# Weight-split pipeline between ScalarE and VectorE done in half units, and the startup order of the first encode matmuls

A Trainium2 kernel in raw Bass, reviewed for correctness before it was run.

## The reference

~~~python
import numpy as np
import jax
import jax.numpy as jnp
def _softmax(x, axis=-1):
    return jax.nn.softmax(x, axis=axis)
def _gelu(x):
    return jax.nn.gelu(x, approximate=True)
def _silu(x):
    return jax.nn.silu(x)
def _sigmoid(x):
    return jax.nn.sigmoid(x)
def _layernorm(x, axis=-1, eps=1e-05):
    m = jnp.mean(x, axis=axis, keepdims=True)
    v = jnp.var(x, axis=axis, keepdims=True)
    return (x - m) / jnp.sqrt(v + eps)
def _scatter_add(tgt, idx, src, axis=0):
    return tgt.at[idx].add(src)
def _segment_sum(src, seg, n):
    return jax.ops.segment_sum(src, seg, n)
kernel_name = 'mk_rec_standalone_d1_rec_r8_5fa24f'
def setup_inputs(seed: int=0):
    np.random.seed(seed)
    _w = jnp.asarray
    def _rec_inputs():
        import jax
        import jax.numpy as jnp
        _rk = jax.random.key(seed)
        r_x = -0.000520686 + 1.00062 * jax.random.normal(jax.random.fold_in(_rk, 1), (2048, 2, 1024), jnp.float32)
        return r_x
    r_x = _rec_inputs()
    def _L0_rec_setup():
        import jax, jax.numpy as jnp
        import numpy as np
        B, L, D, F = (1024, 2, 1024, 4096)
        key = jax.random.key(seed)
        k1, k2, k3 = jax.random.split(key, 3)
        scale = 1.0 / np.sqrt(D)
        x = jax.random.normal(k1, (B, L, D), dtype=jnp.float32)
        W_enc = jax.random.normal(k2, (L, D, F), dtype=jnp.float32) * scale
        b_enc = jnp.zeros((F,), dtype=jnp.float32)
        W_dec = jax.random.normal(k3, (L, F, D), dtype=jnp.float32) * scale
        b_dec = jnp.zeros((L, D), dtype=jnp.float32)
        return {'x': x, 'W_enc': W_enc, 'b_enc': b_enc, 'W_dec': W_dec, 'b_dec': b_dec}
    _L0_rec_all = _L0_rec_setup()
    _L0_rec_in = {k: v for k, v in _L0_rec_all.items() if k in ('W_enc', 'b_enc', 'W_dec', 'b_dec')}
    del _L0_rec_all
    return {'r_x': r_x, 'L0_rec_W_enc': _L0_rec_in['W_enc'], 'L0_rec_b_enc': _L0_rec_in['b_enc'], 'L0_rec_W_dec': _L0_rec_in['W_dec'], 'L0_rec_b_dec': _L0_rec_in['b_dec']}
def reference(r_x, L0_rec_W_enc, L0_rec_b_enc, L0_rec_W_dec, L0_rec_b_dec):
    import jax
    import jax.numpy as jnp
    def _L0_rec_ref(x, W_enc, b_enc, W_dec, b_dec):
        import jax, jax.numpy as jnp
        import numpy as np
        B, L, D, F = (1024, 2, 1024, 4096)
        f = jax.nn.relu(jnp.einsum('bld,ldf->bf', x, W_enc) + b_enc)
        x_hat = jnp.einsum('bf,lfd->bld', f, W_dec) + b_dec
        return x_hat
    y = _L0_rec_ref(r_x, L0_rec_W_enc, L0_rec_b_enc, L0_rec_W_dec, L0_rec_b_dec)
    return y
_drawn_inputs = setup_inputs
def setup_inputs(seed=0):
    import zlib
    import numpy as np
    out = dict(_drawn_inputs(seed))
    spreads = {'L0_rec_b_enc': (0.0, 0.1), 'L0_rec_b_dec': (0.0, 0.1)}
    factors = {}
    for name, (base, spread) in spreads.items():
        noise = np.random.default_rng([zlib.crc32(name.encode()), seed]).standard_normal(out[name].shape)
        drawn = base * np.exp(spread * noise) if base else spread * noise
        out[name] = jnp.asarray(drawn.astype(out[name].dtype))
    for name, factor in factors.items():
        out[name] = (out[name] * factor).astype(out[name].dtype)
    return out
~~~

## The kernel before

This version passed the check below.

~~~python
from contextlib import ExitStack
import concourse.bass as bass
from concourse import mybir
P = 128
ROWS, LAYERS, WIDTH, F = 2048, 2, 1024, 4096
D = LAYERS * WIDTH
N = 512
BLOCKS = ROWS // N
ROW_TILES = N // P
K_TILES = D // P
GROUP = 8
GROUPS = F // P // GROUP
CHUNKS = D // N
UNIT = K_TILES * P
DEC_TILES = UNIT // N
X_TILES = UNIT // N
X_UNITS = K_TILES // X_TILES
PER_CHUNK = GROUP // DEC_TILES
ENC_UNITS = GROUP
DEC_UNITS = CHUNKS * PER_CHUNK
G_UNITS = ENC_UNITS + DEC_UNITS
B_UNITS = GROUPS * G_UNITS
RAW = 2
SLOTS = 2
LATENT_BANKS = 2
OUT_BANKS = ROW_TILES
FIRST = [(k, k + 1) for k in range(X_TILES)] + [(k, k + 2) for k in range(X_TILES, K_TILES, 2)]
QUARTERS = 4
def build(nc, xT, w_enc, b_enc, w_dec, b_dec, out):
    f32, f32r = mybir.dt.float32, mybir.dt.float32r
    ALU, ACT = mybir.AluOpType, mybir.ActivationFunctionType
    with ExitStack() as ctx:
        def sb(name, shape, dt=f32):
            return ctx.enter_context(nc.sbuf_tensor(name, shape, dt))
        def sem(name):
            return ctx.enter_context(nc.semaphore(name))
        x_hi = sb("x_hi", [P, K_TILES, N], f32r)
        x_lo = sb("x_lo", [P, K_TILES, N], f32r)
        f_hi = sb("f_hi", [P, GROUP, N], f32r)
        f_lo = sb("f_lo", [P, GROUP, N], f32r)
        w_hi = sb("w_hi", [P, SLOTS, UNIT], f32r)
        w_lo = sb("w_lo", [P, SLOTS, UNIT], f32r)
        w_raw = sb("w_raw", [P, RAW, UNIT])
        staging = sb("staging", [P, SLOTS, UNIT])
        x_raw, b_dec_rows = staging[:, 0, :], staging[:, 1, :]
        latent = sb("latent", [P, LATENT_BANKS, N])
        out_sum = sb("out_sum", [P, ROW_TILES, D])
        b_enc_cols = sb("b_enc_cols", [P, F // P])
        latent_ps = [ctx.enter_context(nc.psum_tensor(f"latent_ps{i}", [P, N], f32))
                     for i in range(LATENT_BANKS)]
        out_ps = [ctx.enter_context(nc.psum_tensor(f"out_ps{i}", [P, N], f32)) for i in range(OUT_BANKS)]
        w_first_loaded = [sem(f"w_first_loaded{i}") for i in range(len(FIRST))]
        x_first_loaded = [sem(f"x_first_loaded{i}") for i in range(len(FIRST))]
        w_loaded = [sem(f"w_loaded{i}") for i in range(RAW)]
        x_loaded = sem("x_loaded")
        b_enc_loaded = sem("b_enc_loaded")
        b_dec_loaded = sem("b_dec_loaded")
        out_stored = sem("out_stored")
        last_stored = sem("last_stored")
        first_hi_made = sem("first_hi_made")
        first_split = sem("first_split")
        w_hi_made = sem("w_hi_made")
        w_split = sem("w_split")
        x_hi_made = sem("x_hi_made")
        x_split = sem("x_split")
        quarters = sem("quarters")
        latent_made = sem("latent_made")
        latent_split = sem("latent_split")
        out_added = sem("out_added")
        out_free = sem("out_free")
        def unit(b, g, i):
            return b * B_UNITS + g * G_UNITS + i
        def raw_free(u):
            return u - RAW + 1
        def quarter_used(u, q):
            return u * QUARTERS + q + 1
        def unit_used(u):
            return quarter_used(u, QUARTERS - 1)
        def tiles_added(b, g, c):
            return ((b * GROUPS + g) * CHUNKS + c) * ROW_TILES + OUT_BANKS
        def x_part(buf, c):
            return buf[:, c * X_TILES:(c + 1) * X_TILES, :].rearrange("p k n -> p (k n)")
        def first_pieces():
            for n, (k, end) in enumerate(FIRST):
                w = slice(k * P, end * P)
                yield (w_hi[:, :, w], w_lo[:, :, w], staging[:, :, w],
                       w_enc[0:SLOTS, :, w].rearrange("t p n -> p t n"), w_first_loaded[n])
                c, x = k // X_TILES, slice(k % X_TILES * N, (k % X_TILES + end - k) * N)
                yield (x_part(x_hi, c)[:, x], x_part(x_lo, c)[:, x], out_sum[:, c, x],
                       xT[0, c, :, x], x_first_loaded[n])
        block = ctx.enter_context(nc.Block())
        @block.sync
        def _(sp):
            def load_pair(b, g, i, w, n, slots_new=False):
                for s in range(RAW):
                    if not slots_new:
                        sp.wait_ge(w_split, raw_free(unit(b, g, i + s)))
                    sp.dma_start(w_raw[:, s, :], w[g * GROUP + n * RAW + s, :, :],
                                 max_dma_last_dim=UNIT * 4).then_inc(w_loaded[s], 16)
            def load_group(b, g, after_first):
                with sp.Fori(after_first, ENC_UNITS // RAW) as n:
                    load_pair(b, g, n * RAW, w_enc, n)
                with sp.Fori(0, DEC_UNITS // RAW) as n:
                    load_pair(b, g, n * RAW + ENC_UNITS, w_dec, n)
            for _, _, raw, source, arrival in first_pieces():
                sp.dma_start(raw, source).then_inc(arrival, 16)
            load_pair(0, 0, RAW, w_enc, 1, slots_new=True)
            load_group(0, 0, 2)
            with sp.Fori(1, GROUPS) as g:
                load_group(0, g, 0)
            with sp.Fori(1, BLOCKS) as b:
                with sp.Fori(0, GROUPS) as g:
                    load_group(b, g, 0)
            for c in range(CHUNKS):
                for r in range(ROW_TILES):
                    sp.wait_ge(out_added, tiles_added(BLOCKS - 1, GROUPS - 1, c) + r + 1)
                    rows = slice((BLOCKS - 1) * N + r * P, (BLOCKS - 1) * N + (r + 1) * P)
                    cols = slice(c * N, (c + 1) * N)
                    sp.dma_start(out[rows, cols], out_sum[:, r, cols]).then_inc(last_stored, 16)
            sp.wait_ge(last_stored, 16 * CHUNKS * ROW_TILES)
        @block.gpsimd
        def _(pool):
            pool.sem_inc(out_free, 1)
            pool.wait_ge(w_split, 2 * SLOTS)
            pool.dma_start(b_dec_rows, b_dec.partition_broadcast(P)).then_inc(b_dec_loaded, 16)
            with pool.Fori(0, BLOCKS - 1) as b:
                rows = out[bass.ds(b * N, N), :].rearrange("(r p) d -> p r d", p=P)
                for c in range(CHUNKS):
                    cols = slice(c * N, (c + 1) * N)
                    pool.wait_ge(out_added, tiles_added(b, GROUPS - 1, c + 1))
                    pool.dma_start(rows[:, :, cols], out_sum[:, :, cols]).then_inc(out_stored, 16)
                pool.wait_ge(out_stored, b * (16 * CHUNKS) + 16 * CHUNKS)
                pool.sem_inc(out_free, 1)
        @block.scalar
        def _(act):
            def make_w_hi(b, g, i):
                s, r = i % SLOTS, i % RAW
                act.wait_ge(w_loaded[r], (unit(b, g, i) - r) * (16 // RAW))
                act.wait_ge(quarters, unit_used(unit(b, g, i) - SLOTS))
                act.activation(w_hi[:, s, :], w_raw[:, r, :], ACT.Copy).then_inc(w_hi_made, 1)
            def make_latent(b, g, i):
                s = i % LATENT_BANKS
                act.wait_ge(quarters, unit_used(unit(b, g, i)))
                act.wait_ge(latent_split, (b * GROUPS + g) * GROUP + i + 1)
                bias = b_enc_cols[:, bass.ds(g * GROUP + i, 1)]
                act.activation(latent[:, s, :], latent_ps[s][:, :], ACT.Relu, bias=bias)
                act.activation(f_hi[:, i, :], latent_ps[s][:, :], ACT.Relu, bias=bias)\
                    .then_inc(latent_made, 1)
            def load_x(b, c):
                if c > 0:
                    act.wait_ge(x_split, (b - 1) * X_UNITS + c)
                act.dma_start(x_raw, xT[b, c, :, :], max_dma_last_dim=UNIT * 4).then_inc(x_loaded, 16)
            def make_x_hi(b, c):
                act.wait_ge(x_loaded, (b - 1) * (16 * X_UNITS) + 16 * (c + 1))
                act.activation(x_part(x_hi, c), x_raw, ACT.Copy).then_inc(x_hi_made, 1)
            def group(b, g, prepare_x=False, ends=False):
                for i in range(G_UNITS):
                    if not (ends and i + SLOTS >= G_UNITS):
                        make_w_hi(b, g, i + SLOTS)
                    if i < ENC_UNITS:
                        make_latent(b, g, i)
                    if prepare_x:
                        c, odd = divmod(i - ENC_UNITS, PER_CHUNK)
                        if i == 0:
                            load_x(b + 1, 0)
                        elif c >= 0 and not odd:
                            make_x_hi(b + 1, c)
                        elif 0 <= c < X_UNITS - 1:
                            load_x(b + 1, c + 1)
            act.dma_start(b_enc_cols[:, :], b_enc[:, :]).then_inc(b_enc_loaded, 16)
            for hi, _, raw, _, arrival in first_pieces():
                act.wait_ge(arrival, 16)
                act.activation(hi, raw, ACT.Copy).then_inc(first_hi_made, 1)
            act.wait_ge(b_enc_loaded, 16)
            with act.Fori(0, BLOCKS - 1) as b:
                with act.Fori(0, GROUPS - 1) as g:
                    group(b, g)
                group(b, GROUPS - 1, prepare_x=True)
            with act.Fori(0, GROUPS - 1) as g:
                group(BLOCKS - 1, g)
            group(BLOCKS - 1, GROUPS - 1, ends=True)
        @block.vector
        def _(dve):
            def subtract(lo, raw, hi):
                return dve.tensor_tensor(lo, raw, hi.bitcast(f32), ALU.subtract)
            def make_w_lo(b, g, i):
                s, r = i % SLOTS, i % RAW
                dve.wait_ge(w_hi_made, unit(b, g, i) - SLOTS + 1)
                subtract(w_lo[:, s, :], w_raw[:, r, :], w_hi[:, s, :]).then_inc(w_split, 1)
            def split_latent(b, g, i):
                dve.wait_ge(latent_made, (b * GROUPS + g) * GROUP + i + 1)
                subtract(f_lo[:, i, :], latent[:, i % LATENT_BANKS, :], f_hi[:, i, :]).then_inc(latent_split, 1)
            def split_x(b, c):
                dve.wait_ge(x_hi_made, (b - 1) * X_UNITS + c + 1)
                subtract(x_part(x_lo, c), x_raw, x_part(x_hi, c)).then_inc(x_split, 1)
            def add_chunk(b, g, c, first):
                u = unit(b, g, ENC_UNITS + (c + 1) * PER_CHUNK - 1)
                cols = slice(c * N, (c + 1) * N)
                if first and c == 0:
                    dve.wait_ge(b_dec_loaded, 16)
                    dve.wait_ge(out_free, b + 1)
                for r in range(ROW_TILES):
                    dve.wait_ge(quarters, quarter_used(u, r))
                    onto = b_dec_rows[:, cols] if first else out_sum[:, r, cols]
                    dve.tensor_tensor(out_sum[:, r, cols], out_ps[r][:, :], onto, ALU.add)\
                        .then_inc(out_added, 1)
            def group(b, g, first=False, prepare_x=False, ends=False):
                for i in range(G_UNITS):
                    c, odd = divmod(i - ENC_UNITS, PER_CHUNK)
                    if c >= 0 and odd:
                        add_chunk(b, g, c, first)
                    if not (ends and i + SLOTS >= G_UNITS):
                        make_w_lo(b, g, i + SLOTS)
                    if i < ENC_UNITS:
                        split_latent(b, g, i)
                    elif prepare_x and not odd:
                        split_x(b + 1, c)
            dve.sem_inc(latent_split, LATENT_BANKS)
            dve.sem_inc(out_added, OUT_BANKS)
            for n, (hi, lo, raw, _, _) in enumerate(first_pieces()):
                dve.wait_ge(first_hi_made, n + 1)
                split = subtract(lo, raw, hi)
                if n % 2 == 1:
                    split.then_inc(first_split, 1)
                elif n == 2 * len(FIRST) - 2:
                    split.then_inc(w_split, SLOTS)
            with dve.Fori(0, BLOCKS - 1) as b:
                group(b, 0, first=True)
                with dve.Fori(1, GROUPS - 1) as g:
                    group(b, g)
                group(b, GROUPS - 1, prepare_x=True)
            group(BLOCKS - 1, 0, first=True)
            with dve.Fori(1, GROUPS - 1) as g:
                group(BLOCKS - 1, g)
            group(BLOCKS - 1, GROUPS - 1, ends=True)
        @block.tensor
        def _(pe):
            def products(ps, a_hi, a_lo, b_hi, b_lo, start, stop):
                pe.matmul(ps, a_hi, b_hi, start=start, stop=False)
                pe.matmul(ps, a_hi, b_lo, start=False, stop=False)
                return pe.matmul(ps, a_lo, b_hi, start=False, stop=stop)
            def encode_part(j, k_tiles):
                for k in k_tiles:
                    w = slice(k * P, (k + 1) * P)
                    last = products(latent_ps[j][:, :], w_hi[:, j, w], w_lo[:, j, w],
                                    x_hi[:, k, :], x_lo[:, k, :], k == 0, k == K_TILES - 1)
                return last
            def encode(b, g, i, j, first_block):
                pe.wait_ge(w_split, unit(b, g, i) + 1)
                if j == 0 and not first_block:
                    pe.wait_ge(x_split, b * X_UNITS)
                pe.wait_ge(latent_made, (b * GROUPS + g) * GROUP + i - LATENT_BANKS + 1)
                encode_part(j, range(K_TILES)).then_inc(quarters, QUARTERS)
            def decode(b, g, c, h):
                pe.wait_ge(w_split, unit(b, g, ENC_UNITS + c * PER_CHUNK + h) + 1)
                for r in range(ROW_TILES):
                    if h == 0:
                        pe.wait_ge(out_added, tiles_added(b, g, c) - OUT_BANKS + r + 1)
                    for t in range(DEC_TILES):
                        ft = h * DEC_TILES + t
                        if r == 0:
                            pe.wait_ge(latent_split, (b * GROUPS + g) * GROUP + ft + 1 + LATENT_BANKS)
                        w, rows = slice(t * N, (t + 1) * N), slice(r * P, (r + 1) * P)
                        last = products(out_ps[r][:, :], f_hi[:, ft, rows], f_lo[:, ft, rows],
                                        w_hi[:, h, w], w_lo[:, h, w], ft == 0, ft == GROUP - 1)
                    last.then_inc(quarters, 1)
            def group(b, g, after_first=0, first_block=False):
                with pe.Fori(after_first, ENC_UNITS // SLOTS) as n:
                    for j in range(SLOTS):
                        encode(b, g, n * SLOTS + j, j, first_block)
                with pe.Fori(0, CHUNKS) as c:
                    for h in range(PER_CHUNK):
                        decode(b, g, c, h)
            apart = len(FIRST) - 6
            order = [(n, j) for n in range(apart) for j in range(SLOTS)]
            order += [(n, j) for j in range(SLOTS) for n in range(apart, len(FIRST))]
            for n, j in order:
                pe.wait_ge(first_split, n + 1)
                last = encode_part(j, range(*FIRST[n]))
                if n == len(FIRST) - 1:
                    last.then_inc(quarters, QUARTERS)
            group(0, 0, after_first=1, first_block=True)
            with pe.Fori(1, GROUPS) as g:
                group(0, g, first_block=True)
            with pe.Fori(1, BLOCKS) as b:
                with pe.Fori(0, GROUPS) as g:
                    group(b, g)
def kernel(r_x, L0_rec_W_enc, L0_rec_b_enc, L0_rec_W_dec, L0_rec_b_dec):
    import numpy as np
    import concourse.bacc as bacc
    from concourse.bass_utils import run_bass_kernel_spmd
    def packed(a):
        return np.ascontiguousarray(a)
    x = np.asarray(r_x).reshape(BLOCKS, N, X_UNITS, X_TILES, P)
    we = np.asarray(L0_rec_W_enc).reshape(K_TILES, P, F // P, P)
    wd = np.asarray(L0_rec_W_dec).transpose(1, 0, 2).reshape(GROUPS, PER_CHUNK, DEC_TILES, P, CHUNKS, N)
    arrays = {
        "xT": packed(x.transpose(0, 2, 4, 3, 1)).reshape(BLOCKS, X_UNITS, P, UNIT),
        "w_enc": packed(we.transpose(2, 1, 0, 3)).reshape(GROUPS * ENC_UNITS, P, UNIT),
        "b_enc": packed(np.asarray(L0_rec_b_enc).reshape(F // P, P).T),
        "w_dec": packed(wd.transpose(0, 4, 1, 3, 2, 5)).reshape(GROUPS * DEC_UNITS, P, UNIT),
        "b_dec": packed(np.asarray(L0_rec_b_dec).reshape(D)),
    }
    nc = bacc.Bacc("TRN2", target_bir_lowering=False, num_devices=1)
    args = [nc.dram_tensor(name, a.shape, mybir.dt.from_np(a.dtype), kind="ExternalInput").ap()
            for name, a in arrays.items()]
    args.append(nc.dram_tensor("x_hat", [ROWS, D], mybir.dt.float32, kind="ExternalOutput").ap())
    build(nc, *args)
    got = run_bass_kernel_spmd(nc, [arrays], core_ids=[0])
    return got.results[0]["x_hat"].reshape(ROWS, LAYERS, WIDTH)
~~~

## The change

Each fp32 weight unit is split into a float32r high part (ScalarE copy) and a low part (VectorE subtraction) before three-term matmuls. The change does both steps in two 1024-column halves, with one `w_hi_made` increment per half, so VectorE can subtract the first half while ScalarE copies the second. `w_split` still rises once per unit, so the loader and TensorE are untouched. At startup, two more of the first pieces are used for both latent banks as they arrive, so TensorE has more work while later pieces load.

~~~diff
--- before.py
+++ after.py
@@ -136,9 +136,11 @@
             def make_w_hi(b, g, i):
                 s, r = i % SLOTS, i % RAW
                 act.wait_ge(w_loaded[r], (unit(b, g, i) - r) * (16 // RAW))
                 act.wait_ge(quarters, unit_used(unit(b, g, i) - SLOTS))
-                act.activation(w_hi[:, s, :], w_raw[:, r, :], ACT.Copy).then_inc(w_hi_made, 1)
+                for h in range(2):
+                    cols = slice(h * UNIT // 2, (h + 1) * UNIT // 2)
+                    act.activation(w_hi[:, s, cols], w_raw[:, r, cols], ACT.Copy).then_inc(w_hi_made, 1)
             def make_latent(b, g, i):
                 s = i % LATENT_BANKS
                 act.wait_ge(quarters, unit_used(unit(b, g, i)))
                 act.wait_ge(latent_split, (b * GROUPS + g) * GROUP + i + 1)
@@ -184,10 +186,13 @@
             def subtract(lo, raw, hi):
                 return dve.tensor_tensor(lo, raw, hi.bitcast(f32), ALU.subtract)
             def make_w_lo(b, g, i):
                 s, r = i % SLOTS, i % RAW
-                dve.wait_ge(w_hi_made, unit(b, g, i) - SLOTS + 1)
-                subtract(w_lo[:, s, :], w_raw[:, r, :], w_hi[:, s, :]).then_inc(w_split, 1)
+                for h in range(2):
+                    cols = slice(h * UNIT // 2, (h + 1) * UNIT // 2)
+                    dve.wait_ge(w_hi_made, 2 * (unit(b, g, i) - SLOTS) + h + 1)
+                    last = subtract(w_lo[:, s, cols], w_raw[:, r, cols], w_hi[:, s, cols])
+                last.then_inc(w_split, 1)
             def split_latent(b, g, i):
                 dve.wait_ge(latent_made, (b * GROUPS + g) * GROUP + i + 1)
                 subtract(f_lo[:, i, :], latent[:, i % LATENT_BANKS, :], f_hi[:, i, :]).then_inc(latent_split, 1)
             def split_x(b, c):
@@ -270,9 +275,9 @@
                         encode(b, g, n * SLOTS + j, j, first_block)
                 with pe.Fori(0, CHUNKS) as c:
                     for h in range(PER_CHUNK):
                         decode(b, g, c, h)
-            apart = len(FIRST) - 6
+            apart = len(FIRST) - 4
             order = [(n, j) for n in range(apart) for j in range(SLOTS)]
             order += [(n, j) for j in range(SLOTS) for n in range(apart, len(FIRST))]
             for n, j in order:
                 pe.wait_ge(first_split, n + 1)
~~~

## The check

The check is the build for the chip, then a run in the instruction-level simulator with its race detector on. The run must end, and the outputs must be finite and agree with the reference within bounds. The ways it can end:

A. it passes
B. a data race: two accesses to the same memory (SBUF, PSUM or DRAM) that nothing orders, a PSUM bank conflict among them
C. a semaphore race: a wait that different increments can meet, or an increment or clear that is not ordered with a wait and can change what the wait sees
D. deadlock or hang: instructions wait on each other for ever, whether the build finds the cycle, the simulator stops, or the run times out
E. NaN or inf turns up in an output or on the way
F. wrong values: finite, but they differ from the reference by more than the check allows
G. a read of memory that was never written or still holds another tile's data, or an access out of bounds
H. the build refuses the kernel: no space, an operand or instruction that the hardware rules do not allow, or a check of the builder such as low-precision accumulation
I. the chip stops the program with an error

## The review, before the run

**Counts on `w_hi_made`.** Units 0 and 1 come from the first pieces and never touch this semaphore. ScalarE's first `make_w_hi` is for unit 2, and every later unit up to 255 follows once, because `ends` drops the last two. After half `h` of unit u the value is 2(u − 2) + h + 1. VectorE waits for `2 * (unit(b, g, i) - SLOTS) + h + 1`.
- Unit 2 waits for 1 and 2, unit 3 for 3 and 4, unit 255 for 507 and 508. The total is 254 × 2 = 508, so no wait is unreachable or early.
- At a group boundary, i = 17 in group g gives the same number as i = 1 in group g + 1, and no unit repeats.
- Only ScalarE increments this semaphore and only `make_w_lo` waits on it, so no stale wait in the old unit scale remains.

**Counts on `w_split`.** The first pieces add `SLOTS` = 2. `last.then_inc(w_split, 1)` sits after the `h` loop, so each unit adds one. After unit u the value is u + 1, which is what TensorE's `unit(b, g, i) + 1` and the loader's `raw_free(u)` = u − 1 expect. The `b_dec` load's wait for 4 still means unit 3.

**The first-half subtraction carries no increment.** TensorE reads both halves of `w_lo` on the strength of the second half's increment. VectorE runs in order, and the version that passed relies on the same form: the first `w` pieces have no `first_split` increment, and the following `x` piece signals for both. `make_latent` does likewise on ScalarE, with `latent` written before the signalled `f_hi`.

**Reuse of `w_raw`.** The loader overwrites a slot once `w_split` shows unit u − 2 split. That follows the second subtraction, which follows ScalarE's second copy through `w_hi_made`. Both readers of both halves are finished.

**Reuse of `w_hi` and `w_lo`.** ScalarE waits `unit_used(unit(b, g, i) - SLOTS)` on `quarters` before either half. VectorE writes `w_lo` only after a `w_hi_made` increment that follows that wait, so TensorE's reads of unit u − 2 are ordered before both.

**New overlap.** ScalarE may write columns 1024–2047 of `w_hi` while VectorE reads columns 0–1023. The bytes are disjoint, since `h * UNIT // 2` gives 0 and 1024. The first pieces already overlapped disjoint columns of this tensor.

**Startup order.** `FIRST` has 10 entries, so `apart` goes from 4 to 6. Pieces 0–5 run for both j, then 6–9 for j = 0, then for j = 1. Each bank still sees k = 0 to 15 once and in order, with `start` at k = 0 and `stop` at k = 15. Piece 9 adds 4 to `quarters` for each j. `first_split` reaches 10, and waits for lower values pass.

**PSUM.** Each output is 512 fp32 columns. The Trainium skill's page "PSUM — Partial Sum Buffer" puts that at one bank and limits a start flag's clearing to its own bank. The two latent banks can therefore interleave, as four pieces already did.

**Deadlock.** Each engine keeps its unit order, and the halves add only a forward ScalarE-to-VectorE edge. ScalarE's first `quarters` wait, for 4, is met by j = 0, which needs only the first pieces.

**Space, shapes and numerics.** No buffer is added; SBUF stays near 196 KiB per partition. Both halves are dense and carry the same elementwise arithmetic and dtypes. All operands start at partition 0.

**Least trusted place.** The wait expression has an integer on the left of a loop expression (`2 * (...)`), where earlier code put the multiplier on the right. Integer-plus-expression was already used (`group(BLOCKS - 1, g)`), so a reflected product is very likely supported. It also adds one register expression per unit to VectorE's unrolled body.

Chances: A 94%, B 1.5%, C 0.5%, D 1%, E 0.3%, F 0.7%, G 0.3%, H 1.5%, I 0.2%.

Forecast: A.

## The result

The version passed the check.

## Which parts matter

Each of these was run through the same check:

- the change without its part at lines 140 to 140 (from `act.activation(w_hi[:, s, :], w_raw[:, r, :], ACT.Copy).then_inc(w_hi_`) of the kernel before: deadlocked ("DeadlockException: Deadlock detected! / simulate(): machine quiescent with 6 timeline(s) still parked — deadlock: /   core 0 I-1432: parked on SemWait { wait: SyncWait { sync_type: semaphore, id: 129, ant_name: Some("w_hi_made"), wait_mode: sem_ge_reg, wait_value: None, wait_reg: Some("DVE_tmp_1429") }, receive_overhead_ns: 7 }")
- the change without its part at lines 188 to 189 (from `dve.wait_ge(w_hi_made, unit(b, g, i) - SLOTS + 1)`) of the kernel before: failed with a data race ("RaceCondition: Single-core race (core 0) / READ(w_hi) without proper synchronization with prior op WRITE(w_hi) which is Activation instruction #23, but this READ is only synchronized with Activation instructions through #22. / Prior Instruction I-493 : ACT Activation out=[dt.float32r@w_hi_set+1024:[[4096, 128], [1, 1024]]] in=[dt.float32@w_raw_set+1024:[[4096, 128], [1, 1024]], 0, 1, 0] func=ActivationFunctionType.Copy  update:S[w_hi_made]++1")
- the change without its part at lines 274 to 274 (from `apart = len(FIRST) - 6`) of the kernel before: passed the check

## Why

The change holds because both sides of `w_hi_made` moved to half units together, while every other semaphore kept the count it had before.

**Increments against waits.** ScalarE increments `w_hi_made` once per half, and VectorE waits for `2 * (unit(b, g, i) - SLOTS) + h + 1`. Unit 2 needs 1 and 2, unit 3 needs 3 and 4, and unit 255 needs 507 and 508. That last value is the total of 254 units times two. Two runs show what each side does alone.

**Only the waits doubled.** With the ScalarE part left out, the run deadlocked with a wait parked on `w_hi_made`. The message names no trip, so the place is counted from the code.
- VectorE's order is `make_w_lo` for unit 2, `split_latent` 0, then `make_w_lo` for unit 3.
- ScalarE's order is the copies of units 2, 3, 4 and 5, with `make_latent` calls between them.
- Sync loads unit 4, then unit 5.

With one increment per copy, unit 2's wait for 2 is met by unit 3's copy, and unit 3's wait for 3 is met by unit 4's copy. Unit 3's wait for 4 needs unit 5's copy. That copy waits for its load, and the load waits `w_split` at `raw_free(5)` = 4. VectorE supplies that value only after unit 3 is split, so the circle closes.

**Only the increments doubled.** With the old VectorE lines, unit 2 waits for 1, which the first half alone supplies. The full-width subtraction then reads columns 1024–2047 of `w_hi` while the second copy may be writing them. The race report names that write, at `w_hi_set+1024` (slot 0, second half), and says that the read is synchronized only through ScalarE instruction #22, while the write is #23.

**One `w_split` per unit.** `last.then_inc(w_split, 1)` stands after the `h` loop, so the value is u + 1 once unit u is fully split. TensorE, the loader and the `b_dec` load all use that unit. With the increment inside the loop the count would run ahead, letting TensorE read an unfinished `w_lo` and the loader overwrite `w_raw` early (not run). The first subtraction has no increment of its own; the second one, later in the same queue, stands for both, and the race detector accepted this.

**Slot reuse.** ScalarE's wait `act.wait_ge(quarters, unit_used(unit(b, g, i) - SLOTS))` stands before both halves, so TensorE has finished with the slot's earlier unit. VectorE's writes to `w_lo` follow it through `w_hi_made`.

**Startup order.** The `apart` line does not bear on the result, because the kernel passed with it and with the old value. Each latent bank takes k = 0 to 15 once and in order under both values, and the two banks are separate.

The evidence does not show whether either part makes the kernel faster. No run isolates the moved `w_split` increment.

## On a chip

The pass leaves open whether, on a chip, the second subtraction's completion also covers the last writes of the unsignalled first one; the Trainium skill's page "VectorE: DVE Perf Modes" warns that a following VectorE instruction can read a tail too early and reports that one VectorE instruction in between removed this in its measurements, but it gives no correctness test of another engine that reads on the signal of a later instruction. Chip timing and the rounding of the float32r copy are also open, and no run shown measures either on a chip.

## The review in hindsight

The forecast was right. The deciding step was the count of `w_hi_made` with real numbers: "Unit 2 waits for 1 and 2, unit 3 for 3 and 4, unit 255 for 507 and 508", together with the check that "no stale wait in the old unit scale remains". The two runs that each dropped one side failed in just the way a mismatch of scales would, one by deadlock and one by a race.

The second useful step was confirming that `w_split` still rises once per unit, which kept the loader and TensorE out of the change. The startup paragraph was also borne out: the version passes with the new `apart` value, as it does with the old one.

The place it trusted least, an integer to the left of a loop expression, was closed by the pass, since the build accepted it. The deadlock paragraph is brief: it calls the new edge a forward one without saying that this depends on the increments and waits having the same scale. That is no error here, as the scale had been counted earlier in the review.

## What to carry to other kernels

When a change splits a step into halves and signals each half, recount every wait on that semaphore in the new unit, from the first trip to the last. Doubling only the waits can make a step need a later step that depends on it, and doubling only the increments lets a reader start before all of its data is written. Check as well that semaphores which still count whole steps rise once per step, after the last half.
